# A change to a kernel

A Trainium2 kernel in raw Bass. Each change is traced through the code before it is run; then its result is given, and at the end why.

## The inputs

From the reference program:

~~~python
kernel_name = 'mk_gnn_preln_d4_gnn_r32_8c3e6a'
~~~

The reference program's inputs, by name, type and shape:

~~~text
x: float32 [3125, 96]
src: int32 [100000]
dst: int32 [100000]
edge_weight: float32 [100000]
L0_gnn_qW: float32 [96, 96]
L0_gnn_kW: float32 [96, 96]
L0_gnn_vW: float32 [96, 96]
L1_gnn_p_t: float32 [8, 16]
L1_gnn_Wv: float32 [96, 96]
L1_gnn_bv: float32 [96]
L2_gnn_W: float32 [96, 96]
L2_gnn_b: float32 [96]
L3_gnn_w2: float32 [2, 96, 96]
L3_gnn_b2: float32 [96]
L3_gnn_w3: float32 [3, 96, 96]
L3_gnn_b3: float32 [96]
L3_gnn_w4: float32 [4, 96, 96]
L3_gnn_b4: float32 [96]
L3_gnn_attn_w: float32 [288, 3]
L3_gnn_attn_b: float32 [3]
L3_gnn_fus_w: float32 [288, 96]
L3_gnn_fus_b: float32 [96]
L3_gnn_bn_gamma: float32 [96]
L3_gnn_bn_beta: float32 [96]
~~~

## The kernel

This version passes the check below. Parts that the changes do not touch are left out, as marked.

~~~python
import concourse.bass as bass
from concourse import mybir
from contextlib import ExitStack
F32 = mybir.dt.float32
BF16 = mybir.dt.bfloat16
F16 = mybir.dt.float16
I32 = mybir.dt.int32
I16 = mybir.dt.int16
ALU = mybir.AluOpType
ACT = mybir.ActivationFunctionType
AX = mybir.AxisListType
N = 3125
NT = 25
NP = 3136
NL = N - 24 * 128
E = 100000
NPC = NP + 12
CH = 128
NC = 782
EP = NC * CH
W = 4
WS = 2
LH = 795
NW = NP // W
NI = NC + NW - 1
NJ = 14
D = 96
J = EP // 128
NG = 7
FIRST = 6
BIG = 3.0e38
EHI = 22026.465794806718
ELO = 4.5399929762484854e-05
class Count:
    def __init__(self, sem):
        self.sem, self.n = sem, 0
    def up(self):
        self.n += 1
        return 1
class Kern:
    def __init__(self, nc, ctx):
        self.nc, self.ctx, self.sems = nc, ctx, {}
        self.own = {e: Count(self.S("step_" + e)) for e in "vapg"}
        self.PS = ctx.enter_context(nc.psum_tensor("PS", [128, 4096], F32))
    def S(self, name):
        if name not in self.sems:
            self.sems[name] = self.ctx.enter_context(self.nc.semaphore(name))
        return self.sems[name]
    def bank(self, i, n=1):
        return self.PS[:, 512 * i:512 * (i + n)]
    def sb(self, st, name, shape, dt):
        return st.enter_context(self.nc.sbuf_tensor(name, shape, dt))
def meet(e, K, k):
    e.sem_inc(K.S("meet"), 1)
    e.wait_ge(K.S("meet"), 5 * k)
def bcast_in(ap, n, m):
    return ap.unsqueeze(2).to_broadcast([ap.shape[0], n, m])
def bcast_out(ap, n, m):
    return ap.unsqueeze(1).to_broadcast([ap.shape[0], n, m])
def tiles(g):
    return min(4, NT - 4 * g)
def gsl(d_, g):
    return d_[:, 384 * g:384 * g + 96 * tiles(g)]
def fl(ap):
    return ap.rearrange("p t d -> p (t d)")
GI = 5
SETS = 80
SET = 4 * GI
BLOCK = 6 * SET
SLOTS = NJ * BLOCK
PRESENT = [g for g in range(4 * SETS) if GI * (g // 2) < (LH, NI - LH)[g % 2]]
INDEX = {g: i for i, g in enumerate(PRESENT)}
DEEP = 2
RING = 4
HIGH_AT = {3 if j == 1 else 6 * (j - 1) + 1: j for j in range(1, NJ)}
TURN_AT = {4 if j == 1 else 6 * (j - 1) + 3: j for j in range(1, NJ)}
# ... lines 77 to 86 stand in the diff
def before(g):
    return sum(1 for p in PRESENT if p < g)
def alloc_build(K, st):
    sb = K.sb
    K.iotaM = sb(st, "iotaM", [128, 25 * W], I16)
    K.iotaX = sb(st, "iotaX", [128, 128], I16)
    K.KL = sb(st, "KL", [128, RING, 2, BLOCK, 2], I16)
    K.GS = sb(st, "GS", [128, 2, CH], I32)
    K.GD = sb(st, "GD", [128, 2, CH], I32)
    K.dl = sb(st, "dl", [128, CH], F32)
    K.over = sb(st, "over", [128, CH], F32)
    K.under = sb(st, "under", [128, CH], F32)
    K.hi = sb(st, "hi", [128, 2, CH], I32)
    K.key = sb(st, "key", [128, CH], F32)
    K.va = sb(st, "va", [128, CH], F32)
    K.lo = sb(st, "lo", [128, 2, CH], F32)
    K.wI = [sb(st, "wI%d" % h, [b - a, BLOCK], I32) for h, (a, b) in enumerate(PARTS)]
    K.turnW = sb(st, "turnW", [BLOCK, BLOCK], F32)
    K.bankA = sb(st, "bankA", [7, 4], F32)
    K.ct_at = K.nc.lookup_mloc(K.CT).addr
    K.win = sb(st, "win", [BLOCK, NJ], F32)
    K.cI = sb(st, "cI", [BLOCK, NJ], I32)
    K.i4 = sb(st, "i4", [BLOCK, NJ], F32)
    K.jI = sb(st, "jI", [BLOCK, NJ], I32)
    K.row0 = sb(st, "row0", [1, BLOCK], F32)
    K.col0 = sb(st, "col0", [BLOCK, 1], F32)
    K.zf = sb(st, "zf", [128, 1], F32)
    K.onef = sb(st, "onef", [1, 1], F32)
    K.oneh = sb(st, "oneh", [128, 1], F16)
    K.lw = sb(st, "lw", [128, 7], I32)
    K.le = sb(st, "le", [128, 7], F32)
    K.cc = sb(st, "cc", [128, 7], I32)
    K.oneS = sb(st, "oneS", [128, DEEP, SET, 128], F16)
    K.mov = sb(st, "mov", [128, DEEP, SET, 25 * W], F16)
    K.cs = sb(st, "cs", [128, 4], F32)
    with ExitStack() as st2:
        K.iotaS = sb(st2, "iotaS", [128, SLOTS], I16)
# ... lines 124 to 134 stand in the diff
ZG1, ZG2 = 3500, 10500
ZV = ZG2 + 4500
ZA = ZV + 18500
def build_gpsimd(g, K):
    S, own = K.S, K.own["g"]
    g.iota(K.jI[:, :], [[12 * 4 * GI, NJ]], base=0, channel_multiplier=0).then_inc(S("iota"), 1)
    g.iota(K.cc[:, :], [[128, 7]], base=0, channel_multiplier=1).then_inc(S("iota"), 1)
    g.iota(K.iotaS[:, 0:BLOCK], [[GI, 12], [LH, 2], [1, GI]], base=0, channel_multiplier=0,
           allow_small_or_imprecise_dtypes=True).then_inc(S("iota"), 1)
    g.memset(K.identf[:, :], 0.0).then_inc(own.sem, own.up())
    g.wait_ge(own.sem, own.n)
    g.affine_select(out=K.identf[:, :], in_=K.identf[:, :], compare_op=ALU.not_equal, fill=1.0, base=0,
                    pattern=[[-1, 128]], channel_multiplier=1).then_inc(S("identf"), 1)
    g.wait_ge(S("identf"), 1)
    g.tensor_copy(K.identb[:, :], K.identf[:, :]).then_inc(S("identb"), 1)
    g.iota(K.iotaX[:, :], [[1, 128]], base=0, channel_multiplier=0,
           allow_small_or_imprecise_dtypes=True).then_inc(S("iota"), 1)
    g.iota(K.iotaM[:, :], [[1, 25 * W]], base=1, channel_multiplier=0,
           allow_small_or_imprecise_dtypes=True).then_inc(S("iota"), 1)
    g.iota(K.iotaS[:, BLOCK:SLOTS], [[GI, 12 * (NJ - 1)], [LH, 2], [1, GI]], base=GI * 12, channel_multiplier=0,
           allow_small_or_imprecise_dtypes=True).then_inc(S("iota"), 1)
    def gather(j):
        g.indirect_dma_start(out=K.GS[0:BLOCK, j % 2, :], out_offset=None, in_=K.srcp,
                             in_offset=bass.IndirectOffsetOnAxis(ap=K.cI[:, j:j + 1], axis=0)
                             ).then_inc(S("gs_in%d" % (j % 2)), 16)
        g.indirect_dma_start(out=K.GD[0:BLOCK, j % 2, :], out_offset=None, in_=K.dstp,
                             in_offset=bass.IndirectOffsetOnAxis(ap=K.cI[:, j:j + 1], axis=0)
                             ).then_inc(S("gd_in%d" % (j % 2)), 16)
    def keys(j):
        p = slice(0, BLOCK)
        g.wait_ge(S("gd_in%d" % (j % 2)), 16 * (j // 2 + 1))
        g.tensor_scalar(K.dl[p, :], K.GD[p, j % 2, :], K.win[:, j:j + 1], 1.0, ALU.subtract, ALU.add).then_inc(own.sem, own.up())
        g.wait_ge(own.sem, own.n)
        g.tensor_scalar(K.over[p, :], K.dl[p, :], 1.0, None, ALU.is_ge).then_inc(own.sem, own.up())
        g.tensor_scalar(K.under[p, :], K.dl[p, :], float(W), None, ALU.is_le).then_inc(own.sem, own.up())
        g.wait_ge(S("hi"), j + 1)
        g.tensor_scalar(K.key[p, :], K.hi[p, j % 2, :], 1.0, None, ALU.mult).then_inc(own.sem, own.up())
        g.wait_ge(own.sem, own.n)
        g.tensor_tensor(K.key[p, :], K.dl[p, :], K.key[p, :], ALU.add).then_inc(own.sem, own.up())
        g.tensor_tensor(K.over[p, :], K.over[p, :], K.under[p, :], ALU.mult).then_inc(own.sem, own.up())
        g.wait_ge(own.sem, own.n)
        if j:
            g.wait_ge(S("key_turned"), j)
        g.tensor_tensor(K.va[p, :], K.over[p, :], K.key[p, :], ALU.mult).then_inc(S("key"), 1)
    g.wait_ge(S("slot_w"), 1)
    gather(0)
    g.memset(K.CTf[:, 0:ZG1], 0.0).then_inc(S("zero"), 1)
    keys(0)
    g.wait_ge(S("slot_w"), 2)
    gather(1)
    g.memset(K.CTf[:, ZG1:ZG2], 0.0).then_inc(S("zero"), 1)
    for j in range(1, NJ):
        if j + 1 < NJ:
            if j + 1 == PARTS[2][0]:
                g.wait_ge(S("slot_w"), 3)
            g.wait_ge(S("key"), j)
            g.wait_ge(S("lo"), j)
            gather(j + 1)
        keys(j)
    g.wait_ge(S("key"), NJ)
    g.wait_ge(S("lo"), NJ)
def build_sync(q, K):
    S = K.S
    ends = K.dstp[:, CH - 1:CH]
    q.dma_start(K.lw[:, 0:6], ends[0:768, :].rearrange("(t p) s -> p (t s)", p=128),
                allow_slow_non_contiguous=True).then_inc(S("lw_in"), 16)
# ... lines 201 to 213 stand in the diff
    q.wait_ge(S("gs_out"), 16)
# ... lines 215 to 311 stand in the diff
    step = own.sem
    v.memset(K.lw[:, 6:7], 32000).then_inc(S("lw_set"), 1)
    v.memset(K.zf[:, :], 0.0).then_inc(S("zf"), 1)
    v.memset(K.onef[:, :], 1.0)
    for q in range(4):
        v.memset(K.bankA[:, q:q + 1], float(PSUM_AT + BANK_BYTES * q))
    v.memset(K.oneh[:, :], 1.0).then_inc(step, own.up())
    v.wait_ge(S("iota"), 3)
    v.tensor_scalar(K.row0[:, :], K.iotaS[0:1, 0:BLOCK], float(W), None, ALU.mult).then_inc(step, own.up())
    K.row0_at = own.n
    v.wait_ge(S("item0"), 1)
    v.tensor_copy(K.col0[:, :], K.bank(5)[0:BLOCK, 0:1]).then_inc(step, own.up())
    v.wait_ge(step, own.n)
    v.tensor_scalar(K.i4[:, :], K.jI[:, :], K.col0[:, 0:1], None, ALU.add).then_inc(step, own.up())
    v.wait_ge(S("lw_in"), 32)
    v.tensor_scalar(K.lw[:, :], K.lw[:, :], WS, None, ALU.logical_shift_right).then_inc(step, own.up())
    v.wait_ge(step, own.n)
    v.tensor_scalar(K.le[:, :], K.lw[:, :], float(NW - 1), None, ALU.min).then_inc(step, own.up())
    v.wait_ge(step, own.n)
    v.tensor_tensor(K.le[:, :], K.le[:, :], K.cc[:, :], ALU.add).then_inc(step, own.up())
    v.wait_ge(step, own.n)
    def passes(h, t):
        a, b = PARTS[h]
        v.tensor_scalar(K.past[:, t, 0:BLOCK * (b - a)], K.iotaS[:, BLOCK * a:BLOCK * b], K.le[:, t:t + 1], None, ALU.is_gt
                        ).then_inc(S("past"), 1)
    def slots(h):
        a, b = PARTS[h]
        cols, ps = slice(a, b), K.bank(4)[0:BLOCK, a:b]
        v.wait_ge(S("passed"), h + 1)
        v.scalar_tensor_tensor(out=K.win[:, cols], in0=ps, scalar=-float(W), in1=K.i4[:, cols], op0=ALU.mult, op1=ALU.add
                               ).then_inc(step, own.up())
        v.wait_ge(step, own.n)
        v.tensor_scalar(K.cI[:, cols], ps, float(NC - 1), None, ALU.min).then_inc(S("slot_w"), 1)
    def table(h):
        n = PARTS[h][1] - PARTS[h][0]
        v.wait_ge(S("windows"), h + 1)
        ps = K.bank(4)[0:n, 128:128 + BLOCK].rearrange("r (s q k) -> r s q k", q=4, k=GI)
        words = K.wI[h][:, :].rearrange("r (s w) -> r s w", w=SET)
        v.tensor_scalar(words[:, :, 0:4], ps[:, :, :, 0], float(K.ct_at), None, ALU.add).then_inc(step, own.up())
        banks = K.bankA[0:n, :].unsqueeze(1).unsqueeze(3).to_broadcast([n, BLOCK // SET, 4, GI - 1])
        v.tensor_tensor(words[:, :, 4:SET].rearrange("r s (q k) -> r s q k", q=4), ps[:, :, :, 1:GI], banks, ALU.add
                        ).then_inc(S("reg_set"), 1)
    for t in range(7):
        passes(0, t)
    v.wait_ge(S("identf"), 1)
    ident = K.identf[0:BLOCK, 0:BLOCK]
    v.tensor_scalar(K.turnW[:, :], ident, 2.0, None, ALU.mult).then_inc(step, own.up())
    first = ident[:, 0:BLOCK:GI].unsqueeze(2).to_broadcast([BLOCK, BLOCK // GI, GI - 1])
    v.wait_ge(step, own.n)
    v.tensor_tensor(K.turnW[:, :].rearrange("p (m k) -> p m k", k=GI)[:, :, 1:GI],
                    ident.rearrange("p (m k) -> p m k", k=GI)[:, :, 1:GI], first, ALU.subtract).then_inc(step, own.up())
    v.wait_ge(step, own.n)
    rest = K.turnW[:, :].rearrange("p (m k) -> p m k", k=GI)[:, :, 1:GI]
    v.tensor_scalar(rest, rest, 4.0, None, ALU.mult).then_inc(step, own.up())
    slots(0)
    v.wait_ge(S("iota"), 6)
    v.wait_ge(S("passed"), 1)
    for t in range(7):
        passes(1, t)
    def one_hots(out, iota, key, n):
        v_in = iota.rearrange("p (c two) -> p c two", two=2).unsqueeze(1).to_broadcast([128, SET, n // 2, 2])
        k_in = key.unsqueeze(2).to_broadcast([128, SET, n // 2, 2])
        return v.tensor_tensor(out.rearrange("p e (c two) -> p e c two", two=2), v_in, k_in, ALU.is_equal)
    def high(j):
        p = slice(0, BLOCK)
        v.wait_ge(S("gs_in%d" % (j % 2)), 16 * (j // 2 + 1))
        if j >= 2:
            v.wait_ge(S("key"), j - 1)
            v.wait_ge(S("key_turned"), j - 1)
        v.tensor_scalar(K.hi[p, j % 2, :], K.GS[p, j % 2, :], 7, 2, ALU.logical_shift_right, ALU.logical_shift_left
                        ).then_inc(S("hi"), 1)
        v.wait_ge(S("hi"), j + 1)
        v.scalar_tensor_tensor(out=K.lo[p, j % 2, :], in0=K.hi[p, j % 2, :], scalar=-32.0, in1=K.GS[p, j % 2, :],
                               op0=ALU.mult, op1=ALU.add).then_inc(S("lo"), 1)
    high(0)
    slots(1)
    v.memset(K.CTf[:, ZG2:ZV], 0.0).then_inc(S("zero"), 1)
    table(0)
    soft = softmax_pieces(v, K)
    for s in range(SETS):
        j, o = s // 6, SET * (s % 6)
        v.wait_ge(S("items"), j + 1)
        if s >= DEEP:
            v.wait_ge(S("counted"), before(4 * (s - DEEP) + 4))
        one_hots(K.oneS[:, s % DEEP, :, :], K.iotaX[:, :], K.KL[:, j % RING, 1, o:o + SET, :], 128)
        one_hots(K.mov[:, s % DEEP, :, :], K.iotaM[:, :], K.KL[:, j % RING, 0, o:o + SET, :], 25 * W).then_inc(S("one_hot"), 1)
        if s == 0:
            table(1)
        if s in HIGH_AT:
            high(HIGH_AT[s])
        for t in PAST_AT.get(s, ()):
            passes(2, t)
# ... lines 404 to 410 stand in the diff
            next(soft)
    v.wait_ge(step, own.n)
def load_windows(K, e, ety, s, rest):
    j, o = s // 6, SET * (s % 6)
    h = 0 if j == 0 else 1 if j < PARTS[2][0] else 2
    r = j - PARTS[h][0]
    e.wait_ge(K.S("reg_set"), h + 1)
    top = K.ct_at + 2 * W * (NW - 3)
    _, vals = K.nc.values_load_multi_w_load_instructions(
        K.wI[h][r:r + 1, o:o + (SET if rest else 4)], engines=[ety], min_val=K.ct_at, max_val=PSUM_AT + 4 * BANK_BYTES,
        skip_runtime_bounds_check_because="addresses made from a window's first destination by the staircase")
    starts = [(x.with_bounds(min_val=K.ct_at, max_val=top, guaranteed_mod_val=0, out_of_modulus=2) - K.ct_at) // 2
              for x in vals[0:4]]
    inside = [[(x.with_bounds(min_val=PSUM_AT + BANK_BYTES * q, max_val=PSUM_AT + BANK_BYTES * q + 4 * REL_MAX,
                              guaranteed_mod_val=0, out_of_modulus=4) - PSUM_AT) // 4
               for x in vals[4 + (GI - 1) * q:4 + (GI - 1) * (q + 1)]] for q in range(4 if rest else 0)]
    return starts, inside
def build_tensor(t, K):
    S, bank = K.S, K.bank
    t.wait_ge(K.own["v"].sem, K.row0_at)
    t.matmul(bank(5)[0:BLOCK, 0:1], K.row0[:, :], K.onef[:, :], start=True, stop=True).then_inc(S("item0"), 1)
    def sums(h):
        a, b = PARTS[h]
        for j in range(a, b):
            for t_ in range(7):
                if j == a:
                    t.wait_ge(S("past"), 7 * h + t_ + 1)
                m = t.matmul(bank(4)[0:BLOCK, j:j + 1], K.past[:, t_, BLOCK * (j - a):BLOCK * (j - a + 1)], K.oneh[:, :],
                             start=(t_ == 0), stop=(t_ == 6))
        m.then_inc(S("passed"), 1)
    def windows(h):
        a, b = PARTS[h]
        t.wait_ge(S("slot_w"), h + 1)
        if h:
            t.wait_ge(S("reg_set"), h)
        t.matmul(bank(4)[0:b - a, 128:128 + BLOCK], K.win[:, a:b], K.turnW[:, :], start=True, stop=True
                 ).then_inc(S("windows"), 1)
    def turn_items(j):
        t.wait_ge(S("key"), j + 1)
        if j:
            t.wait_ge(S("items"), j)
        t.transpose(bank(6)[:, 0:BLOCK], K.va[0:BLOCK, :], K.identf[0:BLOCK, 0:BLOCK])
        t.wait_ge(S("lo"), j + 1)
        t.transpose(bank(6)[:, BLOCK:2 * BLOCK], K.lo[0:BLOCK, j % 2, :], K.identf[0:BLOCK, 0:BLOCK]
                    ).then_inc(S("key_turned"), 1)
    def soft_turn(n, back):
        t.wait_ge(S("scan_v"), 2 * n + back + 1)
        if not back:
# ... lines 459 to 466 stand in the diff
    turn_items(0)
    windows(1)
    t.wait_ge(S("identb"), 1)
    t.wait_ge(S("zero"), 5)
    for g in PRESENT:
        s, o = g // 4, GI * (g % 4)
        if g % 4 == 0:
            starts = inside = to = None
            starts, inside = load_windows(K, t, mybir.EngineType.PE, s, True)
            t.wait_ge(S("one_hot"), s + 1)
        ps = bank(g % 4)[:, 0:25 * GI * W].rearrange("p (a c) -> p a c", a=25)
        for k in range(GI):
            to = ps[:, :, 0:W] if k == 0 else bass.AP(K.PS, inside[g % 4][k - 1], [[4096, 128], [GI * W, 25], [1, W]])
            t.matmul(to, K.oneS[:, s % DEEP, o + k, :], K.mov[:, s % DEEP, o + k, :].rearrange("p (a w) -> p a w", a=25),
                     start=(k == 0), stop=False, skip_group_check=True)
        if g >= 2:
            t.wait_ge(S("placed"), INDEX[g - 2] + 1)
        t.matmul(ps, K.identb[:, :], K.CT[:, :, bass.ds(starts[g % 4], GI * W)], start=False, stop=True, skip_group_check=True
                 ).then_inc(S("counted"), 1)
        if g == PRESENT[-1] or g // 4 != PRESENT[INDEX[g] + 1] // 4:
            if s == SUM_AT:
                sums(2)
            if s == SLOTS_AT:
                windows(2)
            if s in TURN_AT:
                turn_items(TURN_AT[s])
            if SOFT_AT.get(s) in SOFT_TURN:
                soft_turn(*SOFT_TURN[SOFT_AT[s]])
    t.wait_ge(S("counted"), len(PRESENT))
def build_scalar(a, K):
    S = K.S
    def keep_items(j):
        a.wait_ge(S("key_turned"), j + 1)
        if j >= RING:
            a.wait_ge(S("one_hot"), 6 * (j - RING) + 6)
        a.activation(K.KL[:, j % RING, :, :, :].rearrange("p k i two -> p (k i) two"),
                     bcast_in(K.bank(6)[:, 0:2 * BLOCK], 2 * BLOCK, 2), ACT.Copy).then_inc(S("items"), 1)
    a.wait_ge(S("zf"), 1)
    a.activation(K.CTf[:, ZV:ZA], K.zf[:, 0:1].to_broadcast([128, ZA - ZV]), ACT.Copy).then_inc(S("zero"), 1)
    keep_items(0)
    a.activation(K.CTf[:, ZA:ZT], K.zf[:, 0:1].to_broadcast([128, ZT - ZA]), ACT.Copy).then_inc(S("zero"), 1)
    a.wait_ge(S("zero"), 5)
    for i, g in enumerate(PRESENT):
        s = g // 4
        if g % 4 == 0:
            starts, _ = load_windows(K, a, mybir.EngineType.Activation, s, False)
        a.wait_ge(S("counted"), i + 1)
        a.activation(K.CT[:, :, bass.ds(starts[g % 4], GI * W)],
                     K.bank(g % 4)[:, 0:25 * GI * W].rearrange("p (a c) -> p a c", a=25), ACT.Copy).then_inc(S("placed"), 1)
# ... lines 516 to 524 stand in the diff
    sb = K.sb
    K.X = sb(st, "X", [128, NT, D], F32)
    K.hb = sb(st, "hb", [128, NT, D], F32)
    K.hTb = sb(st, "hTb", [96, 2, 512], F32)
    K.wr = sb(st, "wr", [96, 2, 96], F32)
    K.wsq = sb(st, "wsq", [96, 2, 96], F32)
    K.wqk = sb(st, "wqk", [96, 2, 24, 4], F32)
    K.ones96 = sb(st, "ones96", [96, 128], F32)
    K.wv4 = sb(st, "wv4", [96, 96], F32)
    K.sc = sb(st, "sc", [128, 4, 2], F32)
    K.QH = sb(st, "QH", [96, 2, 2, 2, 512], F16)
    K.RD = sb(st, "RD", [128, 2, 512], F32)
    K.ones32 = sb(st, "ones32", [128, 32], F16)
    K.sel = sb(st, "sel", [128, 1], F32)
def width(b):
    return min(512, NP - 512 * b)
X_IN = ((0, 4), (4, 12), (12, NT))
def qk_bank(b, n):
    return ((1, 2), (7, 4))[b % 2][n]
def proj_gpsimd(g, K):
    S, own = K.S, K.own["g"]
    g.memset(K.tri[:, :], 1.0).then_inc(own.sem, own.up())
    g.wait_ge(own.sem, own.n)
    g.affine_select(out=K.tri[:, :], in_=K.tri[:, :], compare_op=ALU.is_ge, fill=0.0,
                    base=0, pattern=[[1, 128]], channel_multiplier=-1).then_inc(S("tri"), 1)
    g.wait_ge(S("tri"), 1)
    g.wait_ge(S("last_edge"), 1)
def proj_sync(q, K):
    S = K.S
    def x_in(i, a, b):
        q.dma_start(K.X[:, a:b, :], K.x[128 * a:128 * b, :].rearrange("(t p) d -> p t d", p=128)
                    ).then_inc(S("x_in%d" % i), 16)
    x_in(0, *X_IN[0])
    for n, w in enumerate((K.qW, K.kW)):
        q.dma_start(K.wr[:, n, :], w).then_inc(S("w_in"), 16)
    x_in(1, *X_IN[1])
    x_in(2, X_IN[2][0], NT - 1)
    q.wait_ge(S("x_pad"), 1)
    q.dma_start(K.X[0:NL, NT - 1, :], K.x[3072:N, :]).then_inc(S("x_in2"), 16)
    q.dma_start(K.wv4[:, :], K.vW).then_inc(S("wv4_in"), 16)
    q.dma_start(K.WL[0:96, 0, :], K.Wv).then_inc(S("wl_in"), 16)
    q.dma_start(K.WL[0:96, 1, :], K.W2).then_inc(S("wl_in"), 16)
    q.dma_start(K.WL[96:97, 0, :], K.bv.rearrange("(o d) -> o d", o=1)).then_inc(S("wl_in"), 16)
    q.dma_start(K.WL[96:97, 1, :], K.b2.rearrange("(o d) -> o d", o=1)).then_inc(S("wl_in"), 16)
    def store(to, b, n, i):
# ... lines 570 to 572 left out
    for b in range(7):
# ... lines 574 to 579 left out
        if b in (0, 4):
            lo, hi = (0, 12) if b == 0 else (12, NT)
            q.wait_ge(S("x1"), 3 if b == 0 else 7)
            q.dma_start(K.x1_d[:, 96 * lo:96 * hi], fl(K.X[:, lo:hi, :])).then_inc(S("x1_out"), 16)
# ... lines 584 to 586 left out
def proj_vector(v, K):
    S, own = K.S, K.own["v"]
    step = own.sem
    v.memset(K.X[:, NT - 1, :], 0.0).then_inc(S("x_pad"), 1)
# ... lines 591 to 593 left out
    v.tensor_reduce(K.sel[:, :], K.identf[:, 0:128:32], AX.X, ALU.add).then_inc(S("deg_set"), 1)
# ... lines 595 to 597 left out
    bits = [sc[:, i, :].bitcast(I32) for i in range(4)]
    def stats(i):
        v.wait_ge(S("x_in%d" % i), 32 if i == 2 else 16)
        for t in range(*X_IN[i]):
            v.bn_stats(K.bns[:, t, :], K.X[:, t, :]).then_inc(step, own.up())
# ... lines 603 to 608 left out
    def norm(b):
        sl = slice(4 * b, 4 * b + tiles(b))
        for t in range(4 * b, 4 * b + tiles(b)):
            c = v.tensor_scalar(K.hb[:, t, :], K.X[:, t, :], K.mv[:, t, 0:1], K.rs[:, 2, t:t + 1], ALU.subtract, ALU.mult)
        c.then_inc(S("h0"), 1)
        v.wait_ge(S("h0"), b + 1)
        v.scalar_tensor_tensor(out=K.X[:, sl, :], in0=K.hb[:, sl, :], scalar=0.0, in1=K.X[:, sl, :], op0=ALU.max, op1=ALU.add
                               ).then_inc(S("x1"), 1)
    def scales():
        v.wait_ge(S("w_norm"), 1)
        v.tensor_reduce(sc[:, 0, :], K.bank(3)[:, 0:192].rearrange("p (n c) -> p n c", n=2), AX.X, ALU.max
# ... lines 620 to 623 left out
        v.reciprocal(sc[:, 1, :], sc[:, 0, :]).then_inc(step, own.up())
# ... lines 625 to 638 left out
        v.reciprocal(K.unsc, sc[:, 0, 0:1]).then_inc(step, own.up())
# ... lines 640 to 644 left out
    def last_edges():
# ... lines 646 to 649 left out
        v.memset(K.msk[:, :], 1.0).then_inc(step, own.up())
        v.wait_ge(step, own.n)
        v.tensor_tensor_scan(pf[:, 2, :], K.msk[:, :], pf[:, 1, :], 0.0, ALU.mult, ALU.add).then_inc(step, own.up())
        v.wait_ge(step, own.n)
        v.tensor_tensor(pf[:, 2, :], pf[:, 2, :], pf[:, 1, :], ALU.subtract).then_inc(step, own.up())
# ... lines 655 to 657 left out
        v.tensor_scalar(pf[:, 2, :], pf[:, 2, :], 1.0, 0.0, ALU.subtract, ALU.max).then_inc(step, own.up())
        v.wait_ge(step, own.n)
        v.tensor_copy(K.endI[:, :], pf[:, 2, :]).then_inc(S("last_edge"), 1)
        v.tensor_scalar(K.msk[:, :], K.degd, 0.0, None, ALU.is_gt).then_inc(step, own.up())
    def low(b):
        wb = width(b)
        for n in range(2):
            v.wait_ge(S("q_high"), 2 * b + n + 1)
            v.tensor_tensor(K.QH[:, b % 2, n, 1, 0:wb], K.bank(qk_bank(b, n))[0:96, 0:wb], K.QH[:, b % 2, n, 0, 0:wb],
                            ALU.subtract).then_inc(S("q_low"), 1)
# ... lines 668 to 675 left out
    v.reciprocal(K.rs[:, 2, :], K.rs[:, 1, :]).then_inc(step, own.up())
# ... lines 677 to 689 left out
def proj_scalar(a, K):
    S = K.S
    def rows(b):
# ... lines 693 to 713 left out
    rows(0)
    rows(1)
    rows(2)
    a.wait_ge(S("ln0_var"), 1)
    a.activation(K.rs[:, 1, :], K.rs[:, 0, :], ACT.Sqrt).then_inc(S("ln0_std"), 1)
    rows(3)
    rows(4)
    rows(5)
    h_copy(0)
    rows(6)
# ... lines 724 to 730 left out
    a.activation(K.small[:, 140:141], K.identf[:, 0:1], ACT.Exp)
def proj_tensor(t, K):
    S, bank = K.S, K.bank
    def turn(b):
# ... lines 735 to 739 left out
        for i in range(tiles(b)):
            m = t.transpose(bank((0, 3)[b % 2])[0:96, 128 * i:128 * i + 128], K.hb[:, 4 * b + i, :], K.identf[:, :])
# ... lines 742 to 803 left out
    sb = K.sb
    K.Eb = sb(st, "Eb", [128, NE_, 4, 512], F32)
    K.accS = sb(st, "accS", [128, 512], F32)
    K.xb = sb(st, "xb", [128, 1, 4, D], F32)
    K.rec = K.small[:, 104:136].rearrange("p (k c) -> p k c", k=2)
    K.Qb = sb(st, "Qb", [96, 2, 4, 512], F16)
    K.Kb = sb(st, "Kb", [96, NK, 4, 128], F16)
    K.cntv = [K.bank(5).bitcast(F16)[:, 0:512], K.bank(6).bitcast(F16)[:, 0:512]]
    K.accT = K.accS[:, 0:384].rearrange("p (i c) -> p i c", c=24)
# ... lines 813 to 815 left out
def q_pieces(b):
    c, end = 128 * B0[b], min(128 * (B0[b] + BN[b]), NP)
    while c < end:
        w = min(end, 512 * (c // 512) + 512) - c
        yield c, w
        c += w
def q_loaded(b):
    return 16 * sum(len(list(q_pieces(i))) for i in range(b % 2, b + 1, 2))
def attn_gpsimd(g, K):
    S = K.S
# ... lines 826 to 837 left out
def gamma(g, K, t):
    i = sum(t >= b for a, b in X_IN)
    g.indirect_dma_start(out=K.gG[:, t:t + 1], out_offset=None, in_=K.gs_d,
# ... lines 841 to 843 left out
    S = K.S
# ... lines 845 to 882 left out
def attn_tensor(p, K):
    S, bank = K.S, K.bank
# ... lines 885 to 912 left out
    def turn_sums(b):
# ... lines 914 to 916 left out
        for i in range(BN[b]):
            m = p.transpose(bank(7)[:, 128 * i:128 * i + 128], K.accS[:, 128 * i:128 * i + 128], K.identf[:, :])
# ... lines 919 to 936 left out
def attn_scalar(a, K):
    S = K.S
    a.wait_ge(S("attn_set"), 1)
    for it in range(len(ITS)):
        b, t, wb, na, r = dims(it)
        for k in range(2):
# ... lines 943 to 947 left out
            a.activation(e, ps, ACT.Exp, scale=K.unsc[0:r, :]).then_inc(S("score_exp"), 1)
    a.wait_ge(S("score_exp"), 2 * len(ITS))
    a.activation(K.small[:, 140:141], K.identf[:, 0:1], ACT.Sqrt)
def attn_vector(v, K):
    S, own = K.S, K.own["v"]
    step = own.sem
# ... lines 954 to 972 left out
    def add_result(b):
# ... lines 974 to 979 left out
        v.reciprocal(K.rec[:, 1, 0:k], K.rec[:, 0, 0:k]).then_inc(step, own.up())
# ... lines 981 to 999 left out
    sb = K.sb
    K.A = sb(st, "A", [128, NT, D], F32)
    K.H0 = sb(st, "hs0", [128, 3 * NT * D // 2], F32)
    K.HP = [K.H0[:, 0:NT * D].bitcast(F16).rearrange("p (t k d) -> p t k d", k=2, d=D), sb(st, "hs1", [128, NT, 2, D], F16)]
    K.tops = sb(st, "tops", [128, NG + 1], F32)
    K.peak = sb(st, "peak", [128, 2], F32)
    K.rise = sb(st, "rise", [1, 8], F32)
    K.up = sb(st, "up", [128, 2, 2], F32)
    K.row1 = sb(st, "row1", [1, 128], F32)
    K.TR = sb(st, "TR", [128, 4, D], F32)
    K.SG = sb(st, "SG", [128, 2, 4, D], F32)
    K.B = sb(st, "B", [128, NT, D], F32)
    K.ndis = K.small[:, 25:75].rearrange("p (k t) -> p k t", k=2)
    H0 = K.H0
    off = 2 * NT * D // 2
    K.HT = H0[0:97, off:off + 512]
# ... lines 1016 to 1020 left out
    K.GC = carve(4 * 297, 97).rearrange("p (k c) -> p k c", k=4)
    K.FW = carve(3 * 99, 96).rearrange("p (k c) -> p k c", k=3)
    K.WR = carve(2 * 96, 96).rearrange("p (k c) -> p k c", k=2)
    K.WT = carve(3 * 97, 96).rearrange("p (k c) -> p k c", k=3)
    K.AB = carve(3, 97)
    K.TG = carve(2 * 2 * 384).rearrange("p (k s t d) -> p k s t d", k=2, s=2, d=D)
# ... lines 1027 to 1037 left out
    S = K.S
# ... lines 1039 to 1064 left out
    S = K.S
# ... lines 1066 to 1071 left out
def prop_tensor(p, K):
    S, bank = K.S, K.bank
    def linear(c, src, n):
# ... lines 1075 to 1077 left out
        for i in range(n):
            m = p.transpose(bank(6)[0:96, 128 * i:128 * i + 128], src[:, i, :], K.identf[:, :])
# ... lines 1080 to 1117 left out
    def weights(m):
        if 1 <= m <= NPAIR:
# ... lines 1120 to 1123 left out
            p.transpose(bank(6)[0:96, 0:96], K.WR[:, n % 2, :], K.identf[0:96, 0:96]).then_inc(S("w_turned"), 1)
# ... lines 1125 to 1150 left out
    def turn_peaks(k):
        p.wait_ge(S("peaks"), k)
        for i in range(2 if k == 1 else 1):
            m = p.transpose(bank(6)[0:1, 128 * i:128 * i + 128], K.peak[:, i:i + 1], K.identf[:, :])
# ... lines 1155 to 1171 left out
    S = K.S
# ... lines 1173 to 1190 left out
    a.activation(K.rs[:, 1, :], K.rs[:, 0, :], ACT.Sqrt).then_inc(S("deg_std"), 1)
    for t in range(NT + 5):
        if t in L2_AT:
            kind, g = L2_AT[t]
            if kind == "mm":
                lin_copy(NG + g, tiles(g))
            elif kind == "add":
                std("ln3", g + 1, g % 2, g)
    for m in range(1, NPAIR + 2):
        if m <= NPAIR:
            n = m - 1
            a.wait_ge(S("w_turned"), n + 1)
            if n >= 3:
                a.wait_ge(S("w_joined"), n - 2)
            a.activation(K.WT[:, n % 3, 0:96], K.bank(6)[0:96, 0:96], ACT.Copy).then_inc(S("wt_kept"), 1)
        if m >= 2:
            n = m - 2
            i, k = PAIRS[n]
            r = 97 if k == 0 else 96
            a.wait_ge(S("w_joined"), n + 1)
            a.activation(K.GC[0:r, k, 99 * i:99 * i + 99], K.bank(7)[0:r, 0:99], ACT.Copy).then_inc(S("gc_kept"), 1)
def prop_vector(v, K):
    S, own = K.S, K.own["v"]
    step = own.sem
    A, B, SG, TR, dis = K.A, K.B, K.SG, K.TR, K.dis
    pf = K.rs
    v.memset(K.row1[:, :], 1.0)
    v.memset(K.HT[96:97, :], 1.0).then_inc(S("lin_set"), 1)
    def degrees():
        v.wait_ge(S("src_deg"), 1)
        v.tensor_reduce(K.degs, K.bank(FIRST - 1)[:, 0:NT * SRC_W].rearrange("p (a w) -> p a w", w=SRC_W), AX.X, ALU.add
                        ).then_inc(S("src_kept"), 1)
        v.wait_ge(S("src_kept"), 1)
        v.wait_ge(S("h2"), 7)
        v.tensor_scalar(pf[:, 0, :], K.degs, 1.0, None, ALU.max).then_inc(S("deg_max"), 1)
        v.wait_ge(S("deg_std"), 1)
        v.reciprocal(pf[:, 2, :], pf[:, 1, :])
        v.tensor_scalar(pf[:, 0, :], K.degs, 0.0, None, ALU.is_gt).then_inc(step, own.up())
        v.wait_ge(step, own.n)
        v.tensor_tensor(dis, pf[:, 2, :], pf[:, 0, :], ALU.mult).then_inc(step, own.up())
        v.wait_ge(step, own.n)
        v.tensor_tensor(pf[:, 0, :], dis, K.degd, ALU.mult).then_inc(step, own.up())
        v.tensor_reduce(K.peak[:, 1:2], dis, AX.X, ALU.max).then_inc(step, own.up())
        v.wait_ge(step, own.n)
        v.tensor_reduce(K.peak[:, 0:1], pf[:, 0, :], AX.X, ALU.max).then_inc(S("peaks"), 1)
# ... lines 1236 to 1242 stand in the diff
        for i in range(n):
            v.bn_stats(K.bns[:, o + i, :], src[:, i, :]).then_inc(step, own.up())
        v.wait_ge(step, own.n)
        for i in range(n):
            v.bn_aggr(K.mv[:, o + i, :], K.bns[:, o + i, :]).then_inc(step, own.up())
        v.wait_ge(step, own.n)
        v.tensor_scalar(K.rs[:, 0, o:o + n], K.mv[:, o:o + n, 1], 1e-5, None, ALU.add).then_inc(S(var), 1)
    def ln_apply(src, dst, g, slot):
        n, o = tiles(g), 4 * slot
        v.reciprocal(K.rs[:, 2, o:o + n], K.rs[:, 1, o:o + n]).then_inc(step, own.up())
        v.wait_ge(step, own.n)
        for i in range(n):
            v.tensor_scalar(dst[:, i, :], src[:, i, :], K.mv[:, o + i, 0:1], K.rs[:, 2, o + i:o + i + 1],
                            ALU.subtract, ALU.mult).then_inc(step, own.up())
        v.wait_ge(step, own.n)
        return v.tensor_scalar(dst[:, 0:n, :], dst[:, 0:n, :], 0.0, None, ALU.max)
    def split(src, k, g):
        n = tiles(g)
        up = UP if k < 2 else K.up[:, k - 2, 0:1]
        o = [K.HP[k % 2][:, 4 * g:4 * g + n, i, :] for i in range(2)]
        v.tensor_scalar(o[0], src, up, None, ALU.mult).then_inc(step, own.up())
        v.wait_ge(step, own.n)
        v.scalar_tensor_tensor(out=o[1], in0=src, scalar=up, in1=o[0], op0=ALU.mult, op1=ALU.subtract
                               ).then_inc(S("split_" + FIRST_KEYS[k]), 1)
        v.wait_ge(S("split_" + FIRST_KEYS[k]), g + 1)
    def xs(g):
        return B[:, 4 * g:4 * g + tiles(g), :]
    def l1_a(g):
        if 4 * g in (a for a, b in X_IN):
            i = [a for a, b in X_IN].index(4 * g)
            v.wait_ge(S("x_in%d" % i), 48 if i == 2 else 32)
        ln_stats(xs(g), g, g % 2, "ln1_var")
    def l1_b(g):
        if g >= 2:
            v.wait_ge(S("lin_made"), g - 1)
        v.wait_ge(S("ln1_std"), g + 1)
        ln_apply(xs(g), SG[:, g % 2, :, :], g, g % 2).then_inc(S("h1"), 1)
    def l1_c(g):
        n = tiles(g)
        ps = K.bank(7)[:, 0:96 * n].rearrange("p (t d) -> p t d", d=D)
        if 4 * g in (a for a, b in X_IN):
            gamma_sums([a for a, b in X_IN].index(4 * g))
        v.wait_ge(S("lin_made"), g + 1)
        v.wait_ge(step, own.n)
        v.scalar_tensor_tensor(out=TR[:, 0:n, :], in0=ps, scalar=0.0, in1=bcast_in(K.S1[:, 4 * g:4 * g + n], n, D),
# ... lines 1288 to 1307 left out
    def prop_out(dst, k, t):
        r = min(128, NP - 128 * t)
        v.wait_ge(S("propped"), 25 * k + t + 1)
        v.tensor_reduce(dst[0:r, :], K.bank(t % FIRST)[0:r, 0:2 * D].rearrange("p (k d) -> p d k", d=D), AX.X, ALU.add
# ... lines 1312 to 1353 left out
    def first_term(g):
# ... lines 1355 to 1360 left out
        v.tensor_reduce(K.tops[:, g:g + 1], SG[:, g % 2, 0:n, :].rearrange("p t d -> p (t d)"), AX.X, ALU.min).then_inc(step, own.up())
        split(SG[:, g % 2, 0:n, :], 2, g)
    def peak_row(k):
        r, bits = K.rise, K.rise[:, :].bitcast(I32)
        v.wait_ge(S("peaks_turned"), k)
        if k == 1:
            v.tensor_reduce(r[:, 0:2], K.bank(6)[0:1, 0:256].rearrange("p (k c) -> p k c", k=2), AX.X, ALU.max
# ... lines 1368 to 1372 left out
        else:
            v.tensor_reduce(r[:, 3:4], K.bank(6)[0:1, 0:128], AX.X, ALU.min).then_inc(step, own.up())
# ... lines 1375 to 1387 left out
        v.tensor_scalar(bits[:, 7:8], bits[:, 3:4], 14.0, None, ALU.subtract).then_inc(step, own.up())
# ... lines 1389 to 1394 left out
    def later_term(k, out, g):
# ... lines 1396 to 1401 left out
        c = v.tensor_tensor(out[:, sl, :], SG[:, s, 0:n, :], out[:, sl, :], ALU.subtract)
# ... lines 1403 to 1418 left out
    v.tensor_reduce(K.peak[:, 0:1], K.tops[:, 0:NG], AX.X, ALU.min).then_inc(S("peaks"), 1)
# ... lines 1420 to 1442 left out
def nodes(g):
    return slice(128 * MIX[g][0], min(128 * sum(MIX[g]), N))
# ... lines 1445 to 1450 left out
    K.O5 = carve(NT * 297).rearrange("p (t c) -> p t c", c=297)
    K.TT = carve(3 * 512, 97).rearrange("p (s c) -> p s c", s=3)
    K.LG = carve(NT * 3).rearrange("p (t c) -> p t c", c=3)
    K.LM = carve(NT)
    K.PR = carve(2 * 4 * D).rearrange("p (k t c) -> p k t c", k=2, t=4)
    K.HH = carve(NT * D).rearrange("p (t c) -> p t c", c=D)
    K.X3 = carve(NT * D).rearrange("p (t c) -> p t c", c=D)
    K.HC = carve(128 * NT, 96)
    K.BS = carve(len(MIX) * 6, 96).rearrange("p (g c) -> p g c", c=6)
    K.MV = carve(8, 96)
    K.GB = carve(2, 96)
    K.warm = carve(1)
def last_sync(q, K):
    S = K.S
    q.wait_ge(S("propped"), 100)
    for i, src in enumerate((K.gamma, K.beta)):
        q.dma_start(K.GB[:, i:i + 1], src.rearrange("(d o) -> d o", o=1)).then_inc(S("gb_in"), 16)
# ... lines 1468 to 1480 left out
    S = K.S
# ... lines 1482 to 1488 left out
def last_tensor(p, K):
    S, bank = K.S, K.bank
    def turn(t):
# ... lines 1492 to 1498 left out
        for k, src in enumerate((K.TG[:, 0, g % 2, t % 4, :], K.TG[:, 1, g % 2, t % 4, :], K.A[:, t, :], K.B[:, t, :])):
            m = p.transpose(bank((1, 2, 0)[s])[0:96, 128 * k:128 * k + 128], src, K.identf[:, :])
# ... lines 1501 to 1515 left out
    def columns(g):
# ... lines 1517 to 1520 left out
        for i in range(n):
            m = p.transpose(bank((5, 7)[g % 2])[0:96, 128 * i:128 * i + 128], K.HH[:, a + i, :], K.identf[:, :])
        m.then_inc(S("columns"), 1)
    def back(g):
# ... lines 1525 to 1531 left out
        for i in range(n):
            m = p.transpose(bank((0, 1, 2, 3, 4, 6, 0)[g])[:, 96 * i:96 * i + 96], K.HC[:, 128 * (a + i):128 * (a + i) + 128],
                            K.identf[0:96, 0:96])
# ... lines 1535 to 1546 left out
def last_scalar(a, K):
    S = K.S
# ... lines 1549 to 1559 left out
    def exponentials(g):
# ... lines 1561 to 1563 left out
        a.activation(lg, lg, ACT.Exp).then_inc(S("scale_exp"), 1)
    a.activation(K.warm, K.identf[:, 0:1], ACT.Exp)
# ... lines 1566 to 1574 left out
    a.activation(K.warm, K.identf[:, 0:1], ACT.Sqrt)
# ... lines 1576 to 1584 left out
def last_vector(v, K):
    S, own = K.S, K.own["v"]
    step = own.sem
# ... lines 1588 to 1590 left out
    def mix(g):
# ... lines 1592 to 1595 left out
        v.tensor_reduce(lg, Ov[:, sl, :, 96:99].rearrange("p t i c -> p t c i"), AX.X, ALU.add).then_inc(step, own.up())
        v.wait_ge(step, own.n)
        v.tensor_reduce(lm, lg, AX.X, ALU.max).then_inc(step, own.up())
        v.wait_ge(step, own.n)
        v.tensor_tensor(lg, lg, bcast_in(lm, n, 3), ALU.subtract).then_inc(S("less_top"), 1)
        v.wait_ge(S("scale_exp"), g + 1)
        v.tensor_reduce(lm, lg, AX.X, ALU.add).then_inc(step, own.up())
        v.wait_ge(step, own.n)
        v.reciprocal(lm, lm).then_inc(step, own.up())
# ... lines 1605 to 1636 left out
    v.reciprocal(MV[:, 7:8], MV[:, 3:4]).then_inc(step, own.up())
# ... lines 1638 to 1647 left out
def gnn_kernel(nc, x, srcp, dstp, ewp, qW, kW, vW, Wv, bv, W2, b2, w2, bb2, w3, bb3, w4, bb4,
               attn_w, attn_b, fus_w, fus_b, gamma, beta, out):
    with ExitStack() as ctx:
        K = Kern(nc, ctx)
        K.x, K.srcp, K.dstp, K.ewp, K.qW, K.kW, K.vW = x, srcp, dstp, ewp, qW, kW, vW
        K.Wv, K.bv, K.W2, K.b2, K.w2, K.bb2, K.w3, K.bb3, K.w4, K.bb4 = Wv, bv, W2, b2, w2, bb2, w3, bb3, w4, bb4
        K.attn_w, K.attn_b, K.fus_w, K.fus_b, K.gamma, K.beta, K.out = attn_w, attn_b, fus_w, fus_b, gamma, beta, out
        def dram(name, *shape, dt=F32):
            return nc.dram_tensor(name, shape, dt, kind="Internal").ap()
        K.gs_d = dram("gs_d", EP, 1)
        K.x1_d, K.t0_d, K.t1_d, K.x3_d = (dram(n + "_d", 128, NT * D) for n in ("x1", "t0", "t1", "x3"))
        K.qd, K.kd = dram("qd", 7, 4, 24, 4, 512, dt=F16), dram("kd", 7, 4, 24, 4, 512, dt=F16)
        K.CT = K.sb(ctx, "CT", [128, NT, NPC], F16)
        K.identb = K.sb(ctx, "identb", [128, 128], F16)
        K.identf = K.sb(ctx, "identf", [128, 128], F32)
        K.small = K.sb(ctx, "small", [128, 160], F32)
        K.degs, K.degd, K.S1, K.dis = (K.small[:, 25 * i:25 * i + 25] for i in range(4))
        K.endI = K.degs.bitcast(I32)
        K.of = K.small[:, 102:103]
        K.unsc = K.small[:, 103:104]
        with ExitStack() as st:
            alloc_build(K, st)
        K.gG = K.sb(ctx, "gG", [128, NT], F32)
        K.msk = K.sb(ctx, "msk", [128, NT], F32)
        K.bns = K.sb(ctx, "bns", [128, NT, 6], F32)
        K.mv = K.sb(ctx, "mv", [128, NT, 2], F32)
        K.WL = K.sb(ctx, "WL", [97, 2, D], F32)
        K.rs = K.sb(ctx, "rs", [128, 3, NT], F32)
# ... lines 1676 to 1735 left out
_ARGS = ["x", "src", "dst", "edge_weight", "L0_gnn_qW", "L0_gnn_kW", "L0_gnn_vW", "L1_gnn_Wv", "L1_gnn_bv",
         "L2_gnn_W", "L2_gnn_b", "L3_gnn_w2", "L3_gnn_b2", "L3_gnn_w3", "L3_gnn_b3", "L3_gnn_w4", "L3_gnn_b4",
         "L3_gnn_attn_w", "L3_gnn_attn_b", "L3_gnn_fus_w", "L3_gnn_fus_b", "L3_gnn_bn_gamma", "L3_gnn_bn_beta"]
def kernel(**inputs):
# ... lines 1740 to 1745 left out
    for name in _ARGS:
# ... lines 1747 to 1749 left out
        if name in ("src", "dst", "edge_weight"):
            pad = _np.full((EP - E,), 4095 if name == "dst" else 0, a.dtype)
# ... lines 1752 to 1760 left out
~~~

## The check

Each version is built for the chip and then run in the instruction-level simulator with its race detector on. The run must end, and the outputs must be finite and agree with the reference within bounds. A version can fail by a data race, a semaphore race, a deadlock, NaN or inf, wrong values, a read of memory that it has not written, or a refusal by the build. The simulator fills memory that was never written with NaN and refuses most reads of bytes that still belong to an earlier tile.

## Change 1, to the kernel above

~~~diff
--- before.py
+++ after.py
@@ -77,10 +77,10 @@
 PARTS = ((0, 1), (1, 8), (8, NJ))
 PAST_AT = {0: (0, 1, 2, 3), 1: (4, 5, 6)}
 SUM_AT, SLOTS_AT, TABLE_AT = 2, 5, 7
-SOFT_GAPS = (1, 1, 1, 3, 3, 1, 1, 1, 3, 3, 1, 3, 1, 3, 3, 1, 1, 1, 3, 3, 1, 1, 1, 1, 3, 3, 1)
-SOFT_AT = {16 + sum(SOFT_GAPS[:k]): k for k in range(len(SOFT_GAPS))}
-SOFT_TURN = {3: (0, 0), 4: (0, 1), 8: (1, 0), 9: (1, 1), 13: (2, 0), 14: (2, 1), 18: (3, 0), 19: (3, 1), 24: (4, 0),
-             25: (4, 1)}
+SOFT_GAPS = (1, 1, 1, 3, 3, 1, 1, 1, 3, 1, 3, 3, 1)
+SOFT_AT = {18 + sum(SOFT_GAPS[:k]): k for k in range(len(SOFT_GAPS))}
+SOFT_TURN = {3: (0, 0), 4: (0, 1), 10: (1, 0), 11: (1, 1)}
+SOFT_EXP = 8
 PSUM_AT = 0x2000000
 BANK_BYTES = 2048
 REL_MAX = (GI - 1) * W
@@ -124,11 +124,9 @@
         K.past = sb(st2, "past", [128, 7, 7 * BLOCK], F16)
     K.wv = sb(st, "wv", [128, J], F32)
     K.sp = sb(st, "sp", [128, J], BF16)
-    K.sn = sb(st, "sn", [128, J], BF16)
     K.A1 = sb(st, "A1", [128, J], F32)
     K.A2 = sb(st, "A2", [128, J], F32)
     K.A3 = sb(st, "A3", [128, J], F32)
-    K.ie = sb(st, "ie", [128, J], BF16)
     K.rows = sb(st, "rows", [1, 400], F32)
     K.CTf = K.CT[:, :, :].rearrange("p a d -> p (a d)").bitcast(F32)
 ZT = NT * NPC // 2
@@ -201,13 +199,11 @@
     q.wait_ge(S("lw_set"), 1)
     q.dma_start(K.lw[0:NC - 1 - 768, 6:7], ends[768:NC - 1, :], allow_slow_non_contiguous=True).then_inc(S("lw_in"), 16)
     dflat = K.dstp.rearrange("c s -> (c s)")
-    dc, dn, prev = K.A1[:, :].bitcast(I32), K.A2[:, :].bitcast(I32), K.A3[:, :].bitcast(I32)
-    q.wait_ge(S("soft_pad"), 2)
+    dc, prev = K.A1[:, :].bitcast(I32), K.A3[:, :].bitcast(I32)
+    q.wait_ge(S("soft_pad"), 1)
     q.dma_start(dc[:, :], dflat.rearrange("(p j) -> p j", p=128)).then_inc(S("edges_in"), 16)
     q.dma_start(prev[1:128, :], dflat[J - 1:J - 1 + 127 * J].rearrange("(p j) -> p j", p=127)).then_inc(S("edges_in"), 16)
     q.dma_start(prev[0:1, 1:J], dflat[0:J - 1].rearrange("(p j) -> p j", p=1)).then_inc(S("edges_in"), 16)
-    q.dma_start(dn[0:127, :], dflat[1:1 + 127 * J].rearrange("(p j) -> p j", p=127)).then_inc(S("edges_in"), 16)
-    q.dma_start(dn[127:128, 0:J - 1], dflat[127 * J + 1:EP].rearrange("(p j) -> p j", p=1)).then_inc(S("edges_in"), 16)
     q.dma_start(K.wv[:, :], K.ewp.rearrange("(p j) -> p j", p=128)).then_inc(S("edges_in"), 16)
     q.wait_ge(S("soft_done"), 1)
     q.dma_start(K.gs_d.rearrange("(p j) o -> p (j o)", p=128), K.A2[:, :]).then_inc(S("gs_out"), 16)
@@ -215,97 +211,60 @@
 def softmax_pieces(v, K):
     S, own = K.S, K.own["v"]
     step = own.sem
-    dc, dn, prev = K.A1[:, :].bitcast(I32), K.A2[:, :].bitcast(I32), K.A3[:, :].bitcast(I32)
-    wv, sp, sn, A1, A2, A3, ie, cs, rows = K.wv, K.sp, K.sn, K.A1, K.A2, K.A3, K.ie, K.cs, K.rows
-    def turned(t, rev):
-        return t[:, ::-1] if rev else t[:, :]
-    def scan_a(d0, data, op0, op1, neutral, rev):
-        v.wait_ge(step, own.n)
-        v.tensor_tensor_scan(turned(A2, rev), turned(d0, rev), turned(data, rev), neutral, op0, op1).then_inc(step, own.up())
-    def scan_b(d0, rev):
-        end = 0 if rev else J - 1
-        v.tensor_reduce(cs[:, 1:2], d0[:, :], AX.X, ALU.min)
-        v.wait_ge(step, own.n)
-        v.tensor_copy(cs[:, 0:1], A2[:, end:end + 1]).then_inc(S("scan_v"), 1)
-    def scan_c(n, op0, op1, neutral, rev):
+    dc, prev = K.A1[:, :].bitcast(I32), K.A3[:, :].bitcast(I32)
+    wv, sp, A1, A2, A3, cs, rows = K.wv, K.sp, K.A1, K.A2, K.A3, K.cs, K.rows
+    def scan(d0, data, op0, op1, start):
+        v.wait_ge(step, own.n)
+        return v.tensor_tensor_scan(A2[:, :], d0[:, :], data[:, :], start, op0, op1)
+    def row_scan(n, op0, op1, neutral):
         v.wait_ge(S("scan_p"), 2 * n + 1)
         v.tensor_copy(rows[:, 0:256], K.bank(7)[0:1, 0:256]).then_inc(step, own.up())
         v.memset(rows[:, 256:386], neutral).then_inc(step, own.up())
         v.wait_ge(step, own.n)
-        if rev:
-            v.tensor_tensor_scan(rows[:, 256:384][:, ::-1], rows[:, 128:256][:, ::-1], rows[:, 0:128][:, ::-1],
-                                 neutral, op0, op1).then_inc(S("scan_v"), 1)
-        else:
-            v.tensor_tensor_scan(rows[:, 257:385], rows[:, 128:256], rows[:, 0:128], neutral, op0, op1
-                                 ).then_inc(S("scan_v"), 1)
-    def scan_e(n, d0, data, op0, op1, rev):
+        v.tensor_tensor_scan(rows[:, 257:385], rows[:, 128:256], rows[:, 0:128], neutral, op0, op1
+                             ).then_inc(S("scan_v"), 1)
+    def carry(n):
         v.wait_ge(S("scan_p"), 2 * n + 2)
         v.tensor_copy(cs[:, 2:3], K.bank(7)[:, 256:257]).then_inc(step, own.up())
-        v.wait_ge(step, own.n)
-        return v.tensor_tensor_scan(turned(A2, rev), turned(d0, rev), turned(data, rev), cs[:, 2:3], op0, op1)
-    v.wait_ge(S("edges_in"), 6 * 16)
+    v.wait_ge(S("edges_in"), 4 * 16)
     v.tensor_tensor(sp[:, :], dc, prev, ALU.is_equal).then_inc(step, own.up())
-    v.tensor_tensor(sn[:, :], dc, dn, ALU.is_equal).then_inc(step, own.up())
     yield
     v.wait_ge(step, own.n)
-    v.tensor_scalar(ie[:, :], sn[:, :], -1.0, 1.0, ALU.mult, ALU.add).then_inc(step, own.up())
     v.tensor_scalar(A1[:, :], sp[:, :], 1.0, BIG, ALU.subtract, ALU.mult).then_inc(step, own.up())
     yield
-    scan_a(A1, wv, ALU.add, ALU.max, -BIG, False)
+    scan(A1, wv, ALU.add, ALU.max, -BIG).then_inc(step, own.up())
     yield
-    scan_b(A1, False)
+    v.tensor_reduce(cs[:, 1:2], A1[:, :], AX.X, ALU.min).then_inc(step, own.up())
+    v.wait_ge(step, own.n)
+    v.tensor_copy(cs[:, 0:1], A2[:, J - 1:J]).then_inc(S("scan_v"), 1)
     yield
-    scan_c(0, ALU.add, ALU.max, -BIG, False)
+    row_scan(0, ALU.add, ALU.max, -BIG)
     yield
-    scan_e(0, A1, wv, ALU.add, ALU.max, False).then_inc(step, own.up())
+    carry(0)
+    scan(A1, wv, ALU.add, ALU.max, cs[:, 2:3]).then_inc(step, own.up())
     yield
     v.wait_ge(step, own.n)
-    v.tensor_tensor(A3[:, :], A2[:, :], ie[:, :], ALU.mult).then_inc(step, own.up())
+    v.tensor_tensor(A3[:, 1:J], A1[:, 1:J], A2[:, 0:J - 1], ALU.add).then_inc(step, own.up())
+    v.tensor_tensor(A3[:, 0:1], A1[:, 0:1], cs[:, 2:3], ALU.add).then_inc(step, own.up())
     yield
-    scan_a(sn, A3, ALU.mult, ALU.add, 0.0, True)
+    v.wait_ge(step, own.n)
+    v.tensor_tensor(A3[:, :], A3[:, :], A2[:, :], ALU.subtract).then_inc(S("less_max"), 1)
+    v.scalar_tensor_tensor(out=cs[:, 1:2], in0=cs[:, 1:2], scalar=cs[:, 2:3], in1=A2[:, J - 1:J],
+                           op0=ALU.add, op1=ALU.subtract).then_inc(S("less_max"), 1)
     yield
-    scan_b(sn, True)
-    yield
-    scan_c(1, ALU.mult, ALU.add, 0.0, True)
-    yield
-    scan_e(1, sn, A3, ALU.mult, ALU.add, True).then_inc(step, own.up())
-    yield
-    v.wait_ge(step, own.n)
     v.tensor_tensor(A1[:, :], wv[:, :], A2[:, :], ALU.subtract).then_inc(S("less_max"), 1)
     yield
-    v.wait_ge(S("edge_exp"), 1)
-    scan_a(sp, wv, ALU.mult, ALU.add, 0.0, False)
+    v.wait_ge(S("less_max"), 3)
+    v.wait_ge(S("edge_exp"), 3)
+    scan(A3, A1, ALU.mult, ALU.add, 0.0).then_inc(step, own.up())
     yield
-    scan_b(sp, False)
+    v.wait_ge(step, own.n)
+    v.tensor_copy(cs[:, 0:1], A2[:, J - 1:J]).then_inc(S("scan_v"), 1)
     yield
-    scan_c(2, ALU.mult, ALU.add, 0.0, False)
+    row_scan(1, ALU.mult, ALU.add, 0.0)
     yield
-    scan_e(2, sp, wv, ALU.mult, ALU.add, False).then_inc(step, own.up())
-    yield
-    v.wait_ge(step, own.n)
-    v.tensor_tensor(A3[:, :], A2[:, :], ie[:, :], ALU.mult).then_inc(step, own.up())
-    yield
-    scan_a(sn, A3, ALU.mult, ALU.add, 0.0, True)
-    yield
-    scan_b(sn, True)
-    yield
-    scan_c(3, ALU.mult, ALU.add, 0.0, True)
-    yield
-    scan_e(3, sn, A3, ALU.mult, ALU.add, True).then_inc(step, own.up())
-    yield
-    v.wait_ge(step, own.n)
-    v.reciprocal(A1[:, :], A2[:, :]).then_inc(step, own.up())
-    yield
-    v.wait_ge(step, own.n)
-    v.tensor_tensor(A3[:, :], wv[:, :], A1[:, :], ALU.mult).then_inc(step, own.up())
-    yield
-    scan_a(sp, A3, ALU.mult, ALU.add, 0.0, False)
-    yield
-    scan_b(sp, False)
-    yield
-    scan_c(4, ALU.mult, ALU.add, 0.0, False)
-    yield
-    scan_e(4, sp, A3, ALU.mult, ALU.add, False).then_inc(S("soft_done"), 1)
+    carry(1)
+    scan(A3, A1, ALU.mult, ALU.add, cs[:, 2:3]).then_inc(S("soft_done"), 1)
     yield
 def build_vector(v, K):
     S, own = K.S, K.own["v"]
@@ -404,7 +363,6 @@
         if s == SLOTS_AT:
             slots(2)
             v.memset(K.A3[:, 0:1].bitcast(I32), -1).then_inc(S("soft_pad"), 1)
-            v.memset(K.A2[:, J - 1:J].bitcast(I32), 9000).then_inc(S("soft_pad"), 1)
         if s == TABLE_AT:
             table(2)
         if s in SOFT_AT:
@@ -459,8 +417,7 @@
             t.transpose(bank(7)[0:1, 0:128], K.cs[:, 0:1], K.identf[:, :])
             t.transpose(bank(7)[0:1, 128:256], K.cs[:, 1:2], K.identf[:, :]).then_inc(S("scan_p"), 1)
         else:
-            src = K.rows[:, 257:385] if n in (1, 3) else K.rows[:, 256:384]
-            t.transpose(bank(7)[:, 256:257], src, K.identf[0:1, 0:1]).then_inc(S("scan_p"), 1)
+            t.transpose(bank(7)[:, 256:257], K.rows[:, 256:384], K.identf[0:1, 0:1]).then_inc(S("scan_p"), 1)
     sums(0)
     windows(0)
     sums(1)
@@ -516,9 +473,11 @@
         if g == PRESENT[-1] or s != PRESENT[i + 1] // 4:
             if s in TURN_AT:
                 keep_items(TURN_AT[s])
-            if SOFT_AT.get(s) == 11:
-                a.wait_ge(S("less_max"), 1)
-                a.activation(K.wv[:, :], K.A1[:, :], ACT.Exp).then_inc(S("edge_exp"), 1)
+            if SOFT_AT.get(s) == SOFT_EXP:
+                a.wait_ge(S("less_max"), 3)
+                a.activation(K.A3[:, :], K.A3[:, :], ACT.Exp).then_inc(S("edge_exp"), 1)
+                a.activation(K.cs[:, 1:2], K.cs[:, 1:2], ACT.Exp).then_inc(S("edge_exp"), 1)
+                a.activation(K.A1[:, :], K.A1[:, :], ACT.Exp).then_inc(S("edge_exp"), 1)
     a.wait_ge(S("placed"), len(PRESENT))
 TOP = float(2 ** 24)
 def alloc_proj(K, st):
@@ -1236,7 +1195,11 @@
     def gamma_sums(i):
         a, b = X_IN[i]
         v.wait_ge(S("gamma_in%d" % i), 16 * (b - a))
-        v.tensor_tensor(K.S1[:, a:b], K.gG[:, a:b], K.msk[:, a:b], ALU.mult).then_inc(step, own.up())
+        v.reciprocal(K.S1[:, a:b], K.gG[:, a:b]).then_inc(step, own.up())
+        v.wait_ge(step, own.n)
+        v.tensor_tensor(K.S1[:, a:b], K.S1[:, a:b], K.gG[:, a:b], ALU.mult).then_inc(step, own.up())
+        v.wait_ge(step, own.n)
+        v.tensor_tensor(K.S1[:, a:b], K.S1[:, a:b], K.msk[:, a:b], ALU.mult).then_inc(step, own.up())
     def ln_stats(src, g, slot, var):
         n, o = tiles(g), 4 * slot
         v.wait_ge(step, own.n)
~~~

### Trace

1. The diff, in its order.
 - Schedule constants: `SOFT_GAPS` has 13 entries, the base is 18, `SOFT_TURN` has four entries, and `SOFT_EXP = 8`.
 - Allocations: `sn` and `ie` go.
 - Sync: `dn` loads go, and `soft_pad` is waited at 1.
 - `softmax_pieces`: two forward scans replace five; it touches A1, A2, A3, cs, rows, bank 7, `less_max`, `edge_exp`, `scan_v` and `scan_p`.
 - `build_vector`: the A2 pad memset goes.
 - `soft_turn`: the source is always `rows[:, 256:384]`.
 - Scalar: three Exp activations on A3, cs[1:2] and A1.
 - `gamma_sums`: S1 becomes (1/gG)·gG·msk.

2. Schedule. The running sums of the gaps are 0,1,2,3,6,9,10,11,12,15,16,19,22, so pieces 0..12 run at s = 18,19,20,21,24,27,28,29,30,33,34,37,40. The generator has 13 yields: compare, mask, scan, end values, row scan, carry and scan, A3 sum, less_max pair, third less_max, scan, end copy, row scan, final scan. Every `next` meets a yield, so there is no StopIteration.

3. Does any piece wait on something later? Piece 4 (s=24) needs `scan_p` 1, which PE posts after set 21. Piece 5 (27) needs 2, after set 24. Piece 9 (33) needs `edge_exp` 3; ScalarE issues it after set 30 and needs `less_max` 3, given by piece 8 at s=30. Piece 11 (37) needs `scan_p` 3 from set 34, and piece 12 (40) needs 4 from set 37. PE waits `2*n + back + 1` = 1,2,3,4 on `scan_v`, and pieces 3,4,10,11 post exactly those. At s=30 VectorE posts one_hot before running the piece, so the matmuls that ScalarE follows are not blocked. No cycle is found.

4. Sync counts. `edges_in` now has four DMAs (dc, two prev parts, wv), and the wait is 64. `soft_pad` has one increment, from the A3 memset after `slots(2)`, which waits for `passed` 3. That also closes reuse of the iotaS and past bytes by wv, sp and A1: PE finished reading past, and the passes that read iotaS preceded it. A2 is no longer loaded; its first read comes after scan piece 2 has written all J columns.

5. Ordering in the new pieces. VectorE program order does not protect a same-engine read after write, by the Trainium skill's VectorE page. Piece 6 waits step, so the piece 5 scan and cs[2:3] are complete. Piece 7 waits step for both halves of A3, then subtracts A2 in place. The second piece 7 instruction reads cs[1:2] (step from piece 3) and cs[2:3] (step from piece 5). Piece 8 overwrites A1, whose readers in piece 6 are covered by piece 7's step wait. Piece 9 waits `less_max` 3 before A2 is overwritten, and `edge_exp` 3 before A3 and A1 are read. Both semaphores have one incrementing engine and only the full total is waited for.

6. Could PE read cs[1:2] before ScalarE's Exp? Its n=1 turn waits `scan_v` 3, posted by piece 10, behind VectorE's `edge_exp` 3 wait in piece 9. It is ordered. The rows rewrite in row_scan 1 follows `scan_p` 2, so the earlier transpose has read them. Piece 12's A2 overwrite follows piece 10's copy through `scan_v` 3 and `scan_p` 4.

7. Mathematics. A state S with factor exp(mask + m_prev − m) and addend exp(w − m) is the running rescaled sum. The last edge of a destination holds its full sum, at least about 1. The partition product is exp(min mask + carry − m_last), which matches cs[1:2]. The old chain delivered the sum of normalised weights, about 1; `gamma_sums` gives g/g, also about 1. A node without edges gathers an earlier positive value and is masked, so the reciprocal there is finite. Both carries shift by one through `rows[:, 256:384]`, with the neutral element at column 256, which is right for two forward scans.

8. Range of values in partition 0. `v.memset(K.A3[:, 0:1].bitcast(I32), -1)` leaves prev[0,0] = -1, because the third load fills only columns 1..J-1. A real destination is not -1, so sp[0,0] = 0 and A1[0,0] = (0−1)·3.0e38 = -3.0e38. The carry for partition 0 is rows[256] = neutral = -BIG = -3.0e38, and `carry(0)` copies it to cs[0,2].

9. Does anything now add those two into memory? Piece 6: `v.tensor_tensor(A3[:, 0:1], A1[:, 0:1], cs[:, 2:3], ALU.add)`. In partition 0 this is -3.0e38 + -3.0e38 = -6.0e38, beyond the fp32 limit of about 3.4e38, so A3[0,0] is written as -inf. In the old version the same sum arose only inside the scan and `ALU.max` with wv replaced it before anything was written. The new instruction has no max after the add.

10. The same overflow occurs in piece 7. cs[0,1] is the minimum of A1 in partition 0, -3.0e38 because of the boundary at column 0. in0 + scalar is -3.0e38 + -3.0e38 = -inf, and subtracting finite A2 leaves -inf in cs[0,1]. Partitions 1..127 have a finite edge weight maximum as carry, so -3.0e38 plus that stays finite.

11. Does it spread? The ScalarE page of the Trainium skill gives Exp of −Inf as +0. So A3[0,0] and cs[0,1] become 0, and 0·0 + exp(w−m) is finite. The output would be finite and right. The infinity is nevertheless written to SBUF and read by the subtraction and by Exp on every run, and the check counts inf on the way as a failure.

12. Remaining places. `gamma_sums` separates its dependent operations with step waits, and the caller waits step before S1 is used. Dropping two BF16 arrays only frees space. Operands are F32 in SBUF, legal for both engines.

13. Weighing. Synchronisation, counts and final arithmetic hold. The one fault is the certain -inf in partition 0, first at piece 6, on every schedule. The forecast is a stop on a non-finite intermediate; the doubt is whether a harmless -inf that Exp removes is flagged.

Verdict before the run: it produces NaN or inf (chance of passing: 36 in 100).

### Result

The version produced NaN or inf.

~~~text
NonfiniteError: A3 has 1 nonfinite elements, 0.0009990409207161126%
~~~

## Trying a fix

Steps 9 and 10 found it: the 1 nonfinite element of A3 is A3[0,0], and cs[0,1] would follow. The repair can supply a carry into partition 0 that keeps both sums finite. Seeding `row_scan(0, ...)` with 0.0 mends both sums; column 0's mask already cuts off that seed.

~~~diff
--- before.py
+++ after.py
@@ -239,5 +239,5 @@
     v.tensor_copy(cs[:, 0:1], A2[:, J - 1:J]).then_inc(S("scan_v"), 1)
     yield
-    row_scan(0, ALU.add, ALU.max, -BIG)
+    row_scan(0, ALU.add, ALU.max, 0.0)
     yield
     carry(0)
~~~

With rows[256] at 0.0, A3[0,0] and cs[0,1] stay near -3.0e38, and Exp turns them into 0. The row scan and the second max scan both add the -3.0e38 mask to the seed before the max, so the maxima keep their values. No count or allocation moves. The remaining risk is a fault hidden behind the stop, such as the reciprocal of gG or a left-out line; it weighs little. Chance of passing: 87 in 100.

The patched version passed the check.

The pass confirms that, with the seed at 0.0, nothing trips the check, neither the stored sum in `A3` nor anything after it. One line feeds both sums, so no run tests the one in `cs[:, 1:2]` alone. The patched version was not run on a chip. The patch cures the fault: both sums stay near -3.0e38. It adds no order, gives up nothing of the change, and no other printed place needs it.

## Why change 1 failed

The rule comes from the message: the checker can reject a nonfinite value in an intermediate tensor, not only in an output.

The kernel before the change formed the sum of mask and neutral carry only inside the scans, where `ALU.max` with a finite operand replaced it before anything was stored. The new adds in pieces 6 and 7 have no such max.

On a chip the failing value would likely do no harm (not run): the ScalarE page gives Exp of -Inf as 0, the wanted factor, and both infinities pass through Exp before they are multiplied. Only the checker objects.

The trace in hindsight. The forecast was right. Step 9 decided it, on the values of step 8. The message's single element fits both, and shows for A3 that the other partitions stay finite, as step 10 says of them. The open doubt of step 13, whether an infinity that Exp later removes is flagged, is settled: it is. The second overflow of step 10, in `cs[:, 1:2]`, is not named by the message, so the failing run does not show it; the patched version does not have it, since its seed of 0.0 leaves that sum near -3.0e38. Step 7's remark on nodes without edges rests partly on left-out lines of `last_edges`.

To carry over. When a masked scan's add is copied out into a separate stored instruction, add the mask sentinel to the neutral carry for the first partition: two values of -3.0e38 overflow fp32 once no max follows in the same instruction.
